# A change to a kernel

A Trainium2 kernel in raw Bass. Each change is traced through the code before it is run; then its result is given, and at the end why.

## The inputs

From the reference program:

~~~python
kernel_name = 'mk_perceiver_d1_seqx_r2_e72c59'
~~~

The reference program's inputs, by name, type and shape:

~~~text
x: float32 [8, 64, 512]
ctx_1024: float32 [8, 1601, 512]
L0_xattn_Wq1: float32 [16, 512, 32]
L0_xattn_Wk1: float32 [16, 512, 32]
L0_xattn_Wv1: float32 [16, 512, 32]
L0_xattn_bv1: float32 [16, 32]
L0_xattn_Wq2: float32 [16, 512, 32]
L0_xattn_Wk2: float32 [16, 512, 32]
L0_xattn_Wv2: float32 [16, 512, 32]
L0_xattn_bv2: float32 [16, 32]
L0_xattn_g1: float32 [512]
L0_xattn_be1: float32 [512]
L0_xattn_g2: float32 [512]
L0_xattn_be2: float32 [512]
L0_xattn_g3: float32 [512]
L0_xattn_be3: float32 [512]
L0_xattn_Wf1: float32 [512, 2048]
L0_xattn_bf1: float32 [2048]
L0_xattn_Wf2: float32 [2048, 512]
L0_xattn_bf2: float32 [512]
L0_attn_Wq: float32 [512, 512]
L0_attn_Wk: float32 [512, 512]
L0_attn_Wv: float32 [512, 512]
L0_attn_conv_q: float32 [512, 4]
L0_attn_conv_k: float32 [512, 4]
L0_attn_conv_v: float32 [512, 4]
L0_attn_Wb: float32 [512, 4]
L0_attn_Wdec: float32 [512, 4]
L0_attn_Wmix: float32 [512, 4]
L0_attn_conv_mix: float32 [4, 4]
L0_attn_mix_bias: float32 [4]
L0_attn_rms_w: float32 [128]
L0_attn_Wo: float32 [512, 512]
L0_ffn_Wg: float32 [512, 8]
L0_ffn_bg: float32 [8]
L0_ffn_W1: float32 [8, 512, 2048]
L0_ffn_W2: float32 [8, 512, 2048]
L0_ffn_W3: float32 [8, 2048, 512]
~~~

## The kernel

This version passes the check below. Parts that the changes do not touch are left out, as marked.

~~~python
from contextlib import ExitStack
import numpy as np
import concourse.bass as bass
import concourse.mybir as mybir
F32 = mybir.dt.float32
F32R = mybir.dt.float32r
U32 = mybir.dt.uint32
ALU = mybir.AluOpType
ACT = mybir.ActivationFunctionType
AX = mybir.AxisListType
P = 128
B, S, D = 8, 64, 512
TOK = B * S
NT = TOK // P
# ... lines 15 to 22 left out
CT = -(-CTX // P)
LAST = CTX - (CT - 1) * P
EPS = 1e-5
MASKED = -3.0e38
HID = 2048
NH = HID // P
GH = 4
NEXP = 8
CAP = int(TOK / NEXP * 1.25)
TAPS = 4
def build(nc, a, out, debug=None):
    ctx = ExitStack()
    sems = {}
    def sem(name):
        if name not in sems:
            sems[name] = ctx.enter_context(nc.semaphore(name))
        return sems[name]
# ... lines 40 to 42 left out
    sc = ctx.enter_context(nc.psum_tensor("sc", [P, 4, 512], F32))
    ring = [ctx.enter_context(nc.psum_tensor(f"ring{i}", [P, 512], F32)) for i in range(3)]
    pv = ctx.enter_context(nc.psum_tensor("pv", [P, 512], F32))
    bank = [sc[:, 0, :], sc[:, 1, :], sc[:, 2, :], sc[:, 3, :], ring[0][:, :], ring[1][:, :], ring[2][:, :], pv[:, :]]
    ident = at("ident", 0, [P, P])
    ones = at("ones", 512, [P, P])
    stat = at("stat", 1024, [P, NT, 6])
    mv = at("mv", 1152, [P, NT, 2])
    rstd = at("rstd", 1216, [P, NT])
    mhalf = at("mhalf", 1248, [P, 64])
# ... lines 53 to 58 left out
    xa = at("xa", 4096, [P, NT, D])
    R = 12288
# ... lines 61 to 77 left out
    bv2 = at("bv2", V0 + 72992, [P, D])
    half_out = at("half_out", V0 + 75040, [P, NP // 2, E])
    xin = at("xin", K0, [P, NT, D])
# ... lines 81 to 88 left out
    bv1 = at("bv1", K0 + 69888, [P, D])
    g1 = at("g1", K0 + 71936, [P, D])
    be1 = at("be1", K0 + 73984, [P, D])
# ... lines 92 to 94 left out
    sa = at("sa", K0 + 100608, [P, NT, D])
    qb1 = at("qb1", R + 8192, [P, B, NP, P])
# ... lines 97 to 108 left out
            instruction.then_inc(self.sem, 1)
            self.eng.wait_ge(self.sem, self.n)
    def over_tiles(v, n=NT):
# ... lines 112 to 130 stand in the diff
            sp.dma_start(w_in[i][:, :, :], w_dram(name)).then_inc(sem(f"{name}_loaded"), 16)
        for dst, name in ((bv1, "bv1"), (g1, "g1"), (be1, "be1")):
            sp.dma_start(dst[:, :], row_dram(name)).then_inc(sem("self_rows_loaded"), 16)
        sp.dma_start(bv2[:, :], row_dram("bv2")).then_inc(sem("self_rows_loaded"), 16)
        for dst, name in ((wq2, "wq2"), (wk2, "wk2"), (wv2, "wv2")):
            sp.dma_start(dst[:, :, :], w_dram(name)).then_inc(sem("w2_loaded"), 16)
    def pool_self(pool, link):
        link(pool.memset(ident[:, :], 0.0))
# ... lines 139 to 156 stand in the diff
            dve.wait_ge(sem("turned"), 1)
            dve.tensor_copy(nT[:, c, :], bank[c]).then_inc(sem("turned_copied"), 1)
        dve.wait_ge(sem("qb1_zeroed"), 1)
        for c in range(NC):
            dve.wait_ge(sem("self_proj_done"), c + 1)
            for g in (0, 1):
                dve.tensor_scalar(qb1[32 * g:32 * g + 32, :, 2 * c + g // 2, (g % 2) * S:(g % 2) * S + S],
                                  bank[c][32 * g:32 * g + 32, :].rearrange("p (b s) -> p b s", b=B),
# ... lines 165 to 171 left out
        def scores(b):
# ... lines 173 to 177 left out
            link(dve.tensor_tensor(rows, bank[k].rearrange("p (h t) -> p h t", h=NP), over_tiles(mask[:, :], NP), ALU.add))
            link(dve.tensor_reduce(nmax[:, k, :], rows, AX.X, ALU.max, negate=True))
            dve.tensor_tensor(rows, rows, over_width(nmax[:, k, :], S), ALU.add).then_inc(sem("s1_ready"), 1)
        def rest(b):
            k, r = b % 2, slice((b % 2) * S, (b % 2) * S + S)
            dve.wait_ge(sem("p1_ready"), b + 1)
            link(dve.tensor_reduce(esum[:, k, :], p1[:, k, :].rearrange("p (h t) -> p h t", h=NP), AX.X, ALU.add))
# ... lines 185 to 188 left out
            for odd in (0, 1):
                q = slice(odd * S, odd * S + S)
                dve.tensor_tensor(sa[r, b // 2, :].rearrange("p (n h e) -> p n h e", n=NP, h=2)[:, :, odd, :],
                                  bank[6 + k][q, :].rearrange("p (n h e) -> p n h e", n=NP, h=2)[:, :, odd, :],
                                  over_width(rinv[q, k, :], E), ALU.mult).then_inc(sem("sa_written"), 1)
        dve.wait_ge(sem("mask_ready"), 2)
        scores(0)
        for b in range(B):
# ... lines 197 to 211 stand in the diff
        dve.wait_ge(sem("w2_high"), 1)
        dve.tensor_tensor(wk_l[:, :, :], wk2[:, :, :], wk_h[:, :, :].bitcast(F32), ALU.subtract).then_inc(sem("w2_low"), 1)
        dve.wait_ge(sem("w2_high"), 2)
        dve.tensor_tensor(wv_l[:, :, :], wv2[:, :, :], wv_h[:, :, :].bitcast(F32), ALU.subtract).then_inc(sem("w2_low"), 1)
    def act_self(act):
# ... lines 217 to 220 left out
        for c in range(NC):
            act.wait_ge(sem("self_proj_done"), c + 1)
            for g in (2, 3):
                act.mul(qb1[32 * g:32 * g + 32, :, 2 * c + g // 2, (g % 2) * S:(g % 2) * S + S],
                        bank[c][32 * g:32 * g + 32, :].rearrange("p (b s) -> p b s", b=B),
# ... lines 226 to 232 left out
        for b in range(B + 1):
            if b < B:
                k = b % 2
                act.wait_ge(sem("s1_ready"), b + 1)
                if b >= 2:
                    act.wait_ge(sem("pT1_done"), b - 1)
                    act.wait_ge(sem("sa_written"), 2 * (b - 1))
# ... lines 240 to 247 left out
        act.wait_ge(sem("o1_done"), B)
# ... lines 249 to 255 left out
    def pe_self(pe):
        pe.wait_ge(sem("ident_ready"), 1)
        for t in range(NT):
            pe.wait_ge(sem("n0_ready"), t + 1)
            for c in range(NC):
                m = pe.transpose(bank[c][:, t * P:(t + 1) * P], xa[:, t, c * P:(c + 1) * P], ident[:, :])
        m.then_inc(sem("turned"), 1)
        pe.wait_ge(sem("turned_copied"), 4)
        for i, (name, b0) in enumerate((("wq1", 0), ("wk1", 4))):
# ... lines 265 to 285 left out
        for b in range(B):
            k, r = b % 2, slice((b % 2) * S, (b % 2) * S + S)
            if b + 1 < B:
# ... lines 289 to 299 left out
            if b >= 2:
                pe.wait_ge(sem("sa_written"), 2 * (b - 1))
            for p in range(NP):
# ... lines 303 to 310 stand in the diff
        pe.wait_ge(sem("turned_copied"), 8)
        pe.wait_ge(sem("w2_loaded"), 48)
        for j in range(NC):
# ... lines 314 to 316 left out
    PROJ = []
# ... lines 318 to 321 left out
    QUART = -(-CT // 4)
    JOBS = PROJ + [("p", p, q) for p in range(NP) for q in range(QUART)]
    NJ = len(JOBS)
    FIRST_P = len(PROJ)
    LAST_K = max(k for k, j in enumerate(PROJ) if j[0] == "k")
    EARLY = FIRST_P - 2
# ... lines 328 to 354 left out
    def sp_cross(sp, b0, i, first=False):
        b = b0 + 2 * i
        for g in range(NG):
            k, w = (b0 + g) % 2, min(G, CTX - g * G)
            if not (first and g < 2):
# ... lines 360 to 362 left out
    def dve_queries(dve, b0, i):
        b = b0 + 2 * i
        dve.wait_ge(sem("qT_ready"), NC)
        for k in range(12):
# ... lines 367 to 369 left out
            src = qT[own, :, bass.ds(b * S, S)]
            def place(v, r):
                return v[r, :, :].rearrange("p (c h) w -> p c h w", h=2)[:, :, g // 2, (g % 2) * S:(g % 2) * S + S]
            if k < 8:
                dve.tensor_scalar(place(qb_h, own if k < 4 else other), src, 1.0, None, ALU.mult)\
                   .then_inc(sem("queries_ready"), 1)
            else:
                dve.wait_ge(sem("queries_ready"), 12 * b + g + 1)
                dve.tensor_tensor(place(qb_l, own), src, place(qb_h, own).bitcast(F32), ALU.subtract)\
                   .then_inc(sem("queries_ready"), 1)
    def pe_cross(pe, b0, i, first=False):
        b = b0 + 2 * i
        J = NJ * b
        def claim(k):
            if k >= 3:
                pe.wait_ge(sem("job_low"), J + k - 2)
            elif k == 0 and not first:
# ... lines 387 to 409 left out
        def scores(p, half):
# ... lines 411 to 413 left out
            if not (first and p == 0):
# ... lines 415 to 420 left out
        def transposes(p, quarters):
            for q in quarters:
                pe.wait_ge(sem("prob_ready"), 2 * (NP * b + p) + 1 + q // 2)
                k = FIRST_P + QUART * p + q
                claim(k)
                for t in range(4 * q, min(4 * q + 4, CT)):
                    r = tile_rows(t)
                    m = pe.transpose(ring[k % 3][0:r, (t % 4) * P:(t % 4 + 1) * P], prob[:, t * P:t * P + r], ident[:, :])
                m.then_inc(sem("job_done"), 1)
        def outputs(p):
            if p == NP // 2:
                pe.wait_ge(sem("cross_summed"), 4 * b + 2)
            elif p == 0 and not first:
# ... lines 434 to 436 left out
            for t in range(CT):
                r = tile_rows(t)
                if t % 4 == 0:
                    pe.wait_ge(sem("job_low"), J + FIRST_P + QUART * p + t // 4 + 1)
# ... lines 441 to 446 left out
        if first:
# ... lines 448 to 450 left out
        scores(0, 0)
        scores(0, 1)
# ... lines 453 to 462 stand in the diff
    def split_ready(eng, b0, i, g, first=False):
        b = b0 + 2 * i
        k = (b0 + g) % 2
        eng.wait_ge(sem(f"ctx_loaded{k}"), 16 * loads_before(b0, i, g))
        if not (first and g < 2):
            J = NJ * b + last_job(g - 2) + 1 if g >= 2 else NJ * (b - 1) + last_job(NG - 2 + g) + 1
            eng.wait_ge(sem("job_done"), J)
    def act_split(act, b0, i, g, first=False):
        k, w = (b0 + g) % 2, group_width(g)
        split_ready(act, b0, i, g, first)
        act.copy(x_h[:, k, :, 0:w], raw[:, k, :, 0:w]).then_inc(sem("ctx_high"), 1)
    def dve_split(dve, b0, i, g, first=False):
# ... lines 475 to 477 left out
        dve.tensor_tensor(x_l[:, k, :, 0:w], raw[:, k, :, 0:w], x_h[:, k, :, 0:w].bitcast(F32), ALU.subtract)\
           .then_inc(sem("ctx_low"), 1)
    def act_cross(act, b0, i, first=False, last=False):
        b = b0 + 2 * i
        J = NJ * b
        def high(k):
            act.wait_ge(sem("job_done"), J + k + 1)
            for src, hi, _ in job_views(k):
                ins = act.copy(hi, src)
            ins.then_inc(sem("job_high"), 1)
        if first:
# ... lines 489 to 496 left out
        for p in range(NP):
            act.wait_ge(sem("max_ready"), NP * b + p + 1)
            if p >= 1:
                act.wait_ge(sem("job_done"), J + FIRST_P + QUART * p)
# ... lines 501 to 504 left out
            if p == 0:
                for k in range(EARLY, FIRST_P):
                    high(k)
            for k in range(FIRST_P + QUART * p, FIRST_P + QUART * (p + 1)):
# ... lines 509 to 515 stand in the diff
            dve.wait_ge(sem("job_high"), J + k + 1)
            for src, hi, lo in job_views(k):
                ins = dve.tensor_tensor(lo, src, hi.bitcast(F32), ALU.subtract)
            ins.then_inc(sem("job_low"), 1)
        if first:
            dve.wait_ge(sem("queries_zeroed"), 1)
            dve_queries(dve, b0, i)
            dve_split(dve, b0, i, 0, True)
            dve_split(dve, b0, i, 1, True)
        for g in range(NG - 2):
# ... lines 526 to 531 stand in the diff
            lo, hi = HALVES[half]
            dve.wait_ge(sem("scores_done"), 2 * (NP * b + p) + half + 1)
            dve.tensor_reduce(hmax[:, half:half + 1], sc[:, :, :].rearrange("p n w -> p (n w)")[:, lo:hi], AX.X,
# ... lines 535 to 540 left out
        def write_outputs(half):
            n = slice(half * (NP // 2), (half + 1) * (NP // 2))
            total, inverse = esum[:, b0 % 2, n], rinv[:, b0 % 2, n]
            dve.tensor_tensor(total, total, esum_b[:, b0 % 2, n], ALU.add).then_inc(sem("inverse_ready"), 1)
# ... lines 545 to 551 left out
            for odd in (0, 1):
                q = slice(odd * S, odd * S + S)
                dve.wait_ge(sem("cross_copied"), 4 * b + 2 * half + odd + 1)
                dve.tensor_tensor(half_out[q, :, :], parts[q, :, 1, odd, :], half_out[q, :, :], ALU.add)\
# ... lines 556 to 561 left out
                                  over_width(rinv[q, b0 % 2, n], E), ALU.mult).then_inc(sem("cross_written"), 1)
        maximum(0, 0)
        maximum(0, 1)
# ... lines 565 to 578 stand in the diff
                dve_split(dve, b0 + 1, i, p - 1)
        if not last:
            dve_queries(dve, b0 + 1, i)
# ... lines 582 to 584 left out
        dve.tensor_tensor(xa[r, t, :], xa[r, t, :], cat[r, :], ALU.add).then_inc(sem("cross_added"), 1)
    def batches(eng, step, **ends):
        step(eng, 0, 0, first=True)
        with eng.Fori(0, (B - 2) // 2) as i:
            step(eng, 1, i)
            step(eng, 2, i)
        step(eng, B - 1, 0, **ends)
    rows4 = at("rows4", R, [P, 4, D])
    bf2 = at("bf2", R + 8192, [P, D])
    bf1 = at("bf1", R + 10240, [P, NH])
    wf1 = at("wf1", R + 16384, [P, NC, HID])
    wf2 = at("wf2", R + 49152, [P, NH, D])
    hid = at("hid", R + 81920, [P, NH, TOK])
    xT = at("xT", R + 114688, [P, NC, TOK])
    tmp = at("tmp", R + 122880, [P, NT, D])
    xres = at("xres", R + 131072, [P, NT, D])
    def sp_ffn(sp):
        sp.wait_ge(sem("queries_ready"), 12 * B)
        for i, name in enumerate(("g2", "be2", "g3", "be3")):
            sp.dma_start(rows4[:, i, :], row_dram(name)).then_inc(sem("ffn_rows_loaded"), 16)
        sp.wait_ge(sem("job_done"), NJ * (B - 1) + FIRST_P)
        sp.dma_start(wf1[:, :, :], w_dram("wf1")).then_inc(sem("wf1_loaded"), 16)
        sp.wait_ge(sem("scores_done"), 2 * NP * B)
        sp.dma_start(bf2[:, :], row_dram("bf2")).then_inc(sem("ffn_rows_loaded"), 16)
        sp.dma_start(bf1[:, :], a["bf1"]).then_inc(sem("ffn_rows_loaded"), 16)
        sp.dma_start(wf2[:, :, :], w_dram("wf2")).then_inc(sem("wf2_loaded"), 16)
# ... lines 611 to 618 stand in the diff
    def copy_turned(eng, copy, n, chunks, dst):
# ... lines 620 to 655 stand in the diff
        for m in range(0, NH, 2):
            act.wait_ge(sem("hid_done"), m + 1)
            act.activation(hid[:, m, :], bank[4 + m % 4], ACT.Relu, bias=bf1[:, m:m + 1]).then_inc(sem("hid_ready_a"), 1)
    def pe_ffn(pe):
        pe_turn(pe, xa, "xb_ready")
        pe.wait_ge(sem("turned_copied"), 12)
        pe.wait_ge(sem("wf1_loaded"), 16)
        for m in range(NH):
# ... lines 664 to 668 left out
        pe.wait_ge(sem("wf2_loaded"), 16)
        pe.wait_ge(sem("hid_ready_v"), NH // 2)
# ... lines 671 to 677 stand in the diff
    kf = at("kf", R + 81920, [P, GH, TOK])
    qf = at("qf", R + 90112, [P, GH, TOK])
    vf = at("vf", R + 98304, [P, GH, TOK])
# ... lines 681 to 727 left out
    def pool_masks(pool, link):
        pool.wait_ge(sem("outputs_done"), NP * B)
# ... lines 730 to 732 left out
        link(pool.affine_select(out=Z[:, 0, :], in_=Z[:, 0, :], compare_op=ALU.is_gt, fill=0.0, base=0,
                                pattern=[[-1, P]], channel_multiplier=1))
        link(pool.affine_select(out=Z[:, 1, :], in_=Z[:, 1, :], compare_op=ALU.is_gt, fill=0.0, base=0,
                                pattern=[[1, P]], channel_multiplier=-1))
        def between(dst, z, lo, hi):
            link(pool.tensor_scalar(dst, z, float(lo), None, ALU.is_ge))
            link(pool.tensor_scalar(incl[:, :], z, float(hi), None, ALU.is_ge))
            link(pool.tensor_tensor(dst, dst, incl[:, :], ALU.subtract))
# ... lines 741 to 745 left out
        link(pool.tensor_tensor(incl[:, :], Z[:, 1, :], incl[:, :], ALU.subtract))
        link(pool.tensor_tensor(incl[:, :], incl[:, :], ident[:, :], ALU.add))
# ... lines 748 to 758 left out
        return v[:, 4 * t:4 * t + 4, :].rearrange("p m w -> p (m w)")
    def four3(v, t):
        return v[:, 4 * t:4 * t + 4, :]
# ... lines 762 to 768 stand in the diff
        pool.wait_ge(sem("norms_summed"), 1)
        link(pool.tensor_tensor(norms[:, :, :].rearrange("p a m -> p (a m)"), norms[:, :, :].rearrange("p a m -> p (a m)"),
                                mhalf[:, 0:2 * NM], ALU.pow))
        pool.tensor_tensor(scal[:, 0, :], norms[:, 0, :], norms[:, 0, :], ALU.mult).then_inc(sem("norms_ready"), 1)
        for l in range(1, len(LEVELS)):
# ... lines 774 to 779 left out
            for t in range(NT):
                pool.tensor_tensor(four3(nT_s, t), four3(nT_all, t), over_tiles(masks[:, l, :], 4), ALU.mult)\
                    .then_inc(sem("level_ready"), 1)
# ... lines 783 to 791 stand in the diff
        for i, g in enumerate((beta, gamma)):
            dve.wait_ge(sem("gate_tanh"), i + 1)
            dve.tensor_scalar(g[:, :], g[:, :], 0.5, 0.5, ALU.mult, ALU.add).then_inc(sem("gates_ready"), 1)
        logit = bank[6][0:GH, :].rearrange("p (b s) -> p b s", b=B)
        mix3 = mixr[:, :].rearrange("p (b s) -> p b s", b=B)
        dve.wait_ge(sem("gates_done"), 3)
        link(dve.tensor_scalar(mix3, logit, cmix[:, TAPS - 1:TAPS], None, ALU.mult))
        for k in range(1, TAPS):
            ins = dve.scalar_tensor_tensor(mix3[:, :, k:S], logit[:, :, 0:S - k], cmix[:, TAPS - 1 - k:TAPS - k],
                                           mix3[:, :, k:S], ALU.mult, ALU.add)
# ... lines 802 to 805 left out
        dve.scalar_tensor_tensor(mixr[:, :], trow[:, :], 1.0, mixr[:, :], ALU.add, ALU.mult).then_inc(sem("mix_silu"), 1)
        dve.wait_ge(sem("mix_tanh"), 2)
        dve.tensor_scalar(mixr[:, :], trow[:, :], 0.5, 0.5, ALU.mult, ALU.add).then_inc(sem("gates_ready"), 1)
        def dst(n):
            return feats[n // NC][:, n % NC, :]
        for n in range(NPROJ + 2):
            if n < NPROJ:
                x3 = bank[n % 4].rearrange("p (b s) -> p b s", b=B)
                y3 = dst(n).rearrange("p (b s) -> p b s", b=B)
                dve.wait_ge(sem("first_tap"), n + 1)
                for k in range(1, TAPS):
                    ins = dve.scalar_tensor_tensor(y3[:, :, k:S], x3[:, :, 0:S - k],
                                                   conv[:, n // NC, n % NC, TAPS - 1 - k:TAPS - k], y3[:, :, k:S],
                                                   ALU.mult, ALU.add)
# ... lines 820 to 822 left out
            if 1 <= n <= NPROJ:
                m = n - 1
                dve.wait_ge(sem("tanh_first"), m + 1)
                ins = dve.scalar_tensor_tensor(dst(m), th[:, m, :], 1.0, dst(m), ALU.add, ALU.mult)
                ins.then_inc(sem("silu_first" if m < 2 * NC else "values_ready"), 1)
            if 2 <= n < 2 * NC + 2:
                m = n - 2
                dve.wait_ge(sem("tanh_second"), m + 1)
                dve.scalar_tensor_tensor(dst(m), th[:, m, :], 1.0, dst(m), ALU.add, ALU.mult)\
                   .then_inc(sem("feature_ready"), 1)
        for h in range(GH):
# ... lines 834 to 836 left out
            dve.scalar_tensor_tensor(four(ybuf, h), bank[h], 1.0, vf[:, h, :], ALU.subtract, ALU.mult)\
# ... lines 838 to 841 left out
            dve.tensor_tensor_scan(ema[:, h, :], four(tbuf, h), four(ybuf, h), 0.0, ALU.mult, ALU.subtract)\
# ... lines 843 to 846 left out
        dve.tensor_scalar(norms[:, :, :].rearrange("p a m -> p (a m)"), bank[6][:, 0:2 * NM], 16e-6, None, ALU.add)\
# ... lines 848 to 854 left out
        link(dve.tensor_scalar(scal[:, 2, :], mt, -1.0, 1.0, ALU.mult, ALU.add))
# ... lines 856 to 868 left out
        link(dve.tensor_tensor(tbuf[:, :, :], nT_s[:, :, :], over_tiles(mask1[:, :], NM), ALU.mult))
        link(dve.tensor_tensor(xm[:, :, :], over_tiles(ident[:, :], NM), tbuf[:, :, :], ALU.subtract))
        dve.wait_ge(sem("nT_ready"), NT)
        link(dve.tensor_tensor(tbuf[:, :, :], nT_all[:, :, :], over_tiles(masks[:, 0, :], NM), ALU.mult))
        dve.tensor_tensor(xmT[:, :, :], over_tiles(ident[:, :], NM), tbuf[:, :, :], ALU.subtract).then_inc(sem("xm_started"), 1)
        for t in range(NT):
            dve.wait_ge(sem("qk_done"), t + 1)
            dve.tensor_tensor(four3(qk, t), bank3(t), over_tiles(incl[:, :], 4), ALU.mult).then_inc(sem("qk_ready"), 1)
        dve.wait_ge(sem("xm_started"), 1)
        for l in range(1, len(LEVELS) - 1):
            for t in range(NT):
                n = NT * (l - 1) + t
                if l < len(LEVELS) - 2:
                    dve.wait_ge(sem("w_done"), n + 1)
                    dve.tensor_tensor(four(xm, t), four(xm, t), bank[4 + t % 2], ALU.subtract).then_inc(sem("xm_ready"), 1)
                dve.wait_ge(sem("wT_done"), n + 1)
                dve.tensor_tensor(four(xmT, t), four(xmT, t), bank[6 + t % 2], ALU.subtract).then_inc(sem("xmT_ready"), 1)
# ... lines 886 to 891 left out
        for t in range(NT):
            dve.wait_ge(sem("r2_done"), t + 1)
            dve.tensor_tensor(four(rbuf, t), four(rbuf, t), bank[t], ALU.subtract).then_inc(sem("u_ready"), 1)
        for t in range(NT):
# ... lines 896 to 899 left out
            link(dve.tensor_tensor(four(ybuf, t), four(ybuf, t), four(tbuf, t), ALU.add))
        link(dve.tensor_tensor(tbuf[:, :, :], ybuf[:, :, :], ybuf[:, :, :], ALU.mult))
        link(dve.tensor_reduce(norms[:, 0, :], tbuf[:, :, :], AX.X, ALU.add))
        dve.tensor_scalar(norms[:, 0, :], norms[:, 0, :], 1.0 / P, EPS, ALU.mult, ALU.add).then_inc(sem("mean_square"), 1)
        dve.wait_ge(sem("rms_ready"), 1)
        link(dve.tensor_tensor(ybuf[:, :, :], ybuf[:, :, :], over_width(norms[:, 0, :], P), ALU.mult))
        dve.tensor_tensor(ybuf[:, :, :], ybuf[:, :, :], over_tiles(rmsw[:, :], NM), ALU.mult).then_inc(sem("mixed_ready"), 1)
        for c in (0, 1):
            dve.wait_ge(sem("turned"), 5)
            dve.tensor_copy(kf[:, c, :], bank[c]).then_inc(sem("turned_copied"), 1)
# ... lines 910 to 915 stand in the diff
            act.wait_ge(sem("gates_done"), i + 1)
            act.activation(g[:, :], bank[4 + i][0:GH, :], ACT.Tanh, scale=0.5).then_inc(sem("gate_tanh"), 1)
        act.wait_ge(sem("mix_conv"), 1)
# ... lines 919 to 922 left out
        def src(n):
            return feats[n // NC][:, n % NC, :]
        act.wait_ge(sem("delta_small_loaded"), 16 * 9)
        for n in range(NPROJ + 2):
            if n < NPROJ:
                act.wait_ge(sem("proj_done"), n + 1)
                act.activation(src(n), bank[n % 4], ACT.Copy, scale=conv[:, n // NC, n % NC, TAPS - 1:TAPS])\
                   .then_inc(sem("first_tap"), 1)
            if 1 <= n <= NPROJ:
                act.wait_ge(sem("conv_done"), n)
                act.activation(th[:, n - 1, :], src(n - 1), ACT.Tanh, scale=0.5).then_inc(sem("tanh_first"), 1)
            if 2 <= n < 2 * NC + 2:
                act.wait_ge(sem("silu_first"), n - 1)
                act.activation(th[:, n - 2, :], src(n - 2), ACT.Tanh, scale=0.25).then_inc(sem("tanh_second"), 1)
# ... lines 937 to 949 left out
            act.copy(four(ybuf, t), bank[4 + t]).then_inc(sem("c_ready"), 1)
        for c in (2, 3):
# ... lines 952 to 958 stand in the diff
        for i in range(3):
            for c in range(NC):
# ... lines 961 to 992 left out
        def turn(b0, t, src, done):
            for m in range(4 * t, 4 * t + 4):
                k = pe.transpose(bank[b0][:, level_matrix(m)], src(m), ident[:, :])
# ... lines 996 to 1061 left out
    HH = HID // 2
    NG2 = NH // 2
    PERIOD = 4
    place = [16384, 32768, 49152, 65536, 114688, 131072, 98304, 81920]
    w12 = [at(f"w12_{k}", R + place[k], [P, NC, HH]) for k in range(NS)]
    w3 = [at(f"w3_{k}", R + place[k], [P, NH // 2, D]) for k in range(NS)]
# ... lines 1068 to 1071 left out
    n2 = at("n2", R + 147456, [P, NT, D])
# ... lines 1073 to 1076 left out
    hT = at("hT", R + 192512, [P, NH, CAP])
# ... lines 1078 to 1085 left out
    first = at("first", M0 + 1376, [P, NT, NEXP])
# ... lines 1087 to 1093 left out
    def sp_experts(sp):
        freed = {4: ("r1_done", NT), 5: ("o_done", NT), 6: ("ema_turned", NT), 7: ("wo_done", NT)}
        for n in range(NPIECE * NEXP):
            e, j, k = n // NPIECE, n % NPIECE, n % NS
            if n == 0:
                sp.wait_ge(sem("ffn_done"), NT)
# ... lines 1100 to 1103 left out
            if j < 4:
                src = a["ew1" if j % 2 == 0 else "ew2"][e, :, (j // 2) * HH:(j // 2 + 1) * HH]
                sp.dma_start(w12[k][:, :, :], src.rearrange("(c p) n -> p c n", p=P)).then_inc(sem(f"piece_loaded{k}"), 16)
            else:
                src = a["ew3"][e, (j - 4) * HH:(j - 3) * HH, :]
                sp.dma_start(w3[k][:, :, :], src.rearrange("(c p) n -> p c n", p=P)).then_inc(sem(f"piece_loaded{k}"), 16)
    def pool_experts(pool, link):
        pool.wait_ge(sem("turned"), 5)
        link(pool.memset(upper[:, :], 1.0))
        link(pool.affine_select(out=upper[:, :], in_=upper[:, :], compare_op=ALU.is_ge, fill=0.0, base=0,
                                pattern=[[1, P]], channel_multiplier=-1))
        link(pool.iota(topi[:, :, :].rearrange("p t k -> p (t k)")[:, 0:NEXP], pattern=[[1, NEXP]], base=0, channel_multiplier=0))
# ... lines 1116 to 1129 stand in the diff
        link(dve.tensor_tensor(logit[:, :, :], bank[4][:, 0:NT * NEXP].rearrange("p (t e) -> p t e", t=NT),
                               over_tiles(bg[:, :]), ALU.add))
        dve.wait_ge(sem("iotas_ready"), 1)
# ... lines 1133 to 1135 left out
        dve.tensor_tensor(rw[:, 1, :], top[:, :, 1], top[:, :, 0], ALU.subtract).then_inc(sem("margin_ready"), 1)
        link(dve.tensor_copy(topf[:, :, :], topi[:, :, :]))
        link(dve.tensor_tensor(first[:, :, :], over_tiles(iotae[:, :]), over_width(topf[:, :, 0], NEXP), ALU.is_equal))
        link(dve.tensor_tensor(second[:, :, :], over_tiles(iotae[:, :]), over_width(topf[:, :, 1], NEXP), ALU.is_equal))
        dve.tensor_tensor(chosen[:, :, :], first[:, :, :], second[:, :, :], ALU.add).then_inc(sem("chosen_ready"), 1)
        dve.wait_ge(sem("margin_exp"), 1)
        link(dve.tensor_scalar(rw[:, 0, :], rw[:, 1, :], 1.0, None, ALU.add))
        link(dve.reciprocal(rw[:, 0, :], rw[:, 0, :]))
        link(dve.tensor_tensor(rw[:, 1, :], rw[:, 1, :], rw[:, 0, :], ALU.mult))
        link(dve.tensor_tensor(first[:, :, :], first[:, :, :], over_width(rw[:, 0, :], NEXP), ALU.mult))
        link(dve.tensor_tensor(second[:, :, :], second[:, :, :], over_width(rw[:, 1, :], NEXP), ALU.mult))
        link(dve.tensor_tensor(weight[:, :, :], first[:, :, :], second[:, :, :], ALU.add))
# ... lines 1148 to 1151 left out
        link(dve.tensor_scalar(pos[:, :, :], pos[:, :, :], -1.0, None, ALU.add))
        dve.tensor_tensor(slots[:, :, :], over_tiles(iotac[:, :], NT * NEXP),
# ... lines 1154 to 1162 left out
        for e in range(0, NEXP, 2):
            dve.wait_ge(sem("scat_turned"), e + 1)
            dve.tensor_copy(scat[0:CAP, e, :], bank[e][0:CAP, :]).then_inc(sem("scat_ready_v"), 1)
# ... lines 1166 to 1172 stand in the diff
            for c in range(NC):
                k = pe.matmul(bank[4][:, t * NEXP:(t + 1) * NEXP], n2T[:, c, t * P:(t + 1) * P], wg[:, c, :],
                              start=c == 0, stop=c == NC - 1)
# ... lines 1176 to 1184 left out
        for c in range(NC):
            for h in range(2):
                for t in range(NT):
                    k = pe.matmul(bank[c + 4 * h][:, 0:half * CAP], n2[:, t, c * P:(c + 1) * P],
# ... lines 1189 to 1201 left out
        for c in range(NC):
            for t in range(NT):
                pe.matmul(bank[c][:, t * P:(t + 1) * P], xa[:, t, c * P:(c + 1) * P], ident[:, :], start=t == 0, stop=False,
                          skip_group_check=True)
        def hidden(e0, i, g):
            e = e0 + PERIOD * i
            pe.wait_ge(sem("hidden_ready"), NG2 * e + g + (7 if g < 2 else 6))
            half = g // (NG2 // 2)
            places = [(NPIECE * e0 + 2 * half + w) % NS for w in (0, 1)]
            if g % (NG2 // 2) == 0:
                for w in (0, 1):
                    pe.wait_ge(sem(f"piece_loaded{places[w]}"), 16 * (3 * i + (NPIECE * e0 + 2 * half + w) // NS + 1))
# ... lines 1214 to 1216 left out
                    for c in range(NC):
                        k = pe.matmul(bank[4 + g % 3][:, (2 * w + m) * CAP:(2 * w + m + 1) * CAP], w12[places[w]][:, c, f:f + P],
                                      disp[:, c, bass.ds(e * CAP, CAP)], start=c == 0, stop=c == NC - 1)
# ... lines 1220 to 1228 stand in the diff
                k = pe.matmul(bank[7][0:CAP, :], hT[:, f, :], w3[n % NS][:, f % (NH // 2), :], start=f == 0, stop=f == NH - 1)
                if f == NH // 2 - 1:
                    k.then_inc(sem("pieces_used"), 5)
                if f == NH - 1:
                    k.then_inc(sem("down_done"), 1)
        def scatter(e0, i):
            e = e0 + PERIOD * i
            pe.wait_ge(sem("eout_ready"), e + 2)
            for c in range(NC):
                k = pe.matmul(bank[c], eout[:, c * P:(c + 1) * P], scat[:, bass.ds(e, 1), :].rearrange("p e t -> p (e t)"),
                              start=False, stop=False, skip_group_check=True)
            k.then_inc(sem("pieces_used"), 1)
        with pe.Fori(0, NEXP // PERIOD) as i:
# ... lines 1242 to 1249 stand in the diff
                k = pe.transpose(bank[4 + t % 4][:, c * P:(c + 1) * P], yT[:, c, t * P:(t + 1) * P], ident[:, :])
            k.then_inc(sem("y_turned"), 1)
    def act_experts(act):
# ... lines 1253 to 1264 left out
        act.copy(rstd[:, :], rstd[:, :]).then_inc(sem("eout_ready"), 1)
        with act.Fori(0, NEXP // PERIOD) as i:
            for e0 in range(PERIOD):
                e = e0 + PERIOD * i
                for g in range(NG2):
                    act.wait_ge(sem("hidden_done"), NG2 * e + g + 1)
# ... lines 1271 to 1277 left out
    def dve_experts_loop(dve):
        with dve.Fori(0, NEXP // PERIOD) as i:
            for e0 in range(PERIOD):
                e = e0 + PERIOD * i
                for g in range(NG2):
                    n = NG2 * e + g
                    dve.wait_ge(sem("hidden_tanh"), n + 1)
                    dve.scalar_tensor_tensor(eth[:, g % 3, :], eth[:, g % 3, :], 1.0, bank[4 + g % 3][:, 0:2 * CAP],
                                             ALU.add, ALU.mult).then_inc(sem("gate_ready"), 1)
                    dve.wait_ge(sem("gate_ready"), n + 1)
                    dve.tensor_tensor(hT[:, 2 * g:2 * g + 2, :].rearrange("p f s -> p (f s)"), eth[:, g % 3, :],
                                      bank[4 + g % 3][:, 2 * CAP:4 * CAP], ALU.mult).then_inc(sem("hidden_ready"), 1)
# ... lines 1290 to 1292 left out
        for t in range(NT):
            dve.wait_ge(sem("y_turned"), t + 1)
            dve.tensor_copy(xa[:, t, :], bank[4 + t % 4]).then_inc(sem("result_ready"), 1)
    @block.sync
    def _(sp):
        sp_self(sp)
        batches(sp, sp_cross)
# ... lines 1300 to 1302 left out
        for t in range(NT):
            sp.wait_ge(sem("result_ready"), t + 1)
            sp.dma_start(out_dram[:, t, :], xa[:, t, :]).then_inc(sem("out_written"), 16)
        sp.wait_ge(sem("out_written"), 16 * NT)
    @block.gpsimd
    def _(pool):
        link = Chain(pool, "pool_chain")
        pool_self(pool, link)
# ... lines 1311 to 1326 stand in the diff
        dve_experts_loop(dve)
    @block.scalar
    def _(act):
        act_self(act)
        batches(act, act_cross, last=True)
# ... lines 1332 to 1335 left out
    def _(pe):
        pe_self(pe)
        batches(pe, pe_cross)
# ... lines 1339 to 1341 left out
def kernel(**inputs):
# ... lines 1343 to 1349 left out
    for name in ("bv1", "bv2", "g1", "be1", "g2", "be2", "g3", "be3", "bf2"):
# ... lines 1351 to 1353 left out
    arrays["bf1"] = get("L0_xattn_bf1").reshape(NH, P).T
# ... lines 1355 to 1369 left out
    out = nc.dram_tensor("out", (B, S, D), F32, kind="ExternalOutput").ap()
# ... lines 1371 to 1373 left out
~~~

## The check

Each version is built for the chip and then run in the instruction-level simulator with its race detector on. The run must end, and the outputs must be finite and agree with the reference within bounds. A version can fail by a data race, a semaphore race, a deadlock, NaN or inf, wrong values, a read of memory that it has not written, or a refusal by the build. The simulator fills memory that was never written with NaN and refuses most reads of bytes that still belong to an earlier tile. The race detector takes semaphore waits and drains, with what follows from them, as order. Queue order serves between TensorE's matmuls and transposes, except in the row-tile case below; on another engine it does not order a compute instruction's write after an earlier compute instruction's read, whatever the distance. It also counts as data races, when nothing orders them, two engines on one PSUM bank and 32-partition quadrant, reads included; two matmuls from different row tiles of one tiling mode into one bank and quadrant; and two Pool instructions in which different Q7 cores both read or both write the same 16 partitions, the cores being counted from each operand's start partition. A wait on an engine's compute instruction covers its earlier compute instructions. Most reads of SBUF or PSUM bytes last written under another tensor's name are refused, padding included.

## Change 1, to the kernel above

~~~diff
--- before.py
+++ after.py
@@ -112,19 +112,23 @@
         return v.unsqueeze(1).to_broadcast([v.shape[0], n, v.shape[1]])
     def over_width(v, w):
         return v.unsqueeze(2).to_broadcast([v.shape[0], v.shape[1], w])
-    def norm_stats(dve, link, src):
-        for t in range(NT):
-            link(dve.bn_stats(stat[:, t, :], src[:, t, :]))
-        for t in range(NT):
-            dve.bn_aggr(mv[:, t, :], stat[:, t, :]).then_inc(sem("variance_ready"), 1)
-    def norm_rstd(pool, link, n):
-        pool.wait_ge(sem("variance_ready"), NT * (n + 1))
-        link(pool.tensor_scalar(rstd[:, :], mv[:, :, 1], EPS, None, ALU.add))
-        pool.tensor_tensor(rstd[:, :], rstd[:, :], mhalf[:, 0:NT], ALU.pow).then_inc(sem("rstd_ready"), 1)
-    def norm_apply(dve, n, dst, src, t, sem_name=None):
-        if t == 0:
-            dve.wait_ge(sem("rstd_ready"), n + 1)
+    def norm_count(n, t):
+        return 3 * NT + 2 * t + n - 2 if n in (3, 4) else NT * n + t + 1
+    def norm_stats(dve, link, src, t):
+        link(dve.bn_stats(stat[:, t, :], src[:, t, :]))
+        dve.bn_aggr(mv[:, t, :], stat[:, t, :]).then_inc(sem("variance_ready"), 1)
+    def norm_rstd(pool, link, n, t):
+        pool.wait_ge(sem("variance_ready"), norm_count(n, t))
+        link(pool.tensor_scalar(rstd[:, t:t + 1], mv[:, t, 1:2], EPS, None, ALU.add))
+        pool.tensor_tensor(rstd[:, t:t + 1], rstd[:, t:t + 1], mhalf[:, 0:1], ALU.pow).then_inc(sem("rstd_ready"), 1)
+    def norm_apply(dve, n, dst, src, t):
+        dve.wait_ge(sem("rstd_ready"), norm_count(n, t))
         return dve.tensor_scalar(dst[:, t, :], src[:, t, :], mv[:, t, 0:1], rstd[:, t:t + 1], ALU.subtract, ALU.mult)
+    def norm_affine(dve, link, n, dst, src, t, gain, shift):
+        dve.wait_ge(sem("variance_ready"), norm_count(n, t))
+        link(dve.scalar_tensor_tensor(src[:, t, :], src[:, t, :], mv[:, t, 0:1], gain, ALU.subtract, ALU.mult))
+        dve.wait_ge(sem("rstd_ready"), norm_count(n, t))
+        return dve.scalar_tensor_tensor(dst[:, t, :], src[:, t, :], rstd[:, t:t + 1], shift, ALU.mult, ALU.add)
     def sp_self(sp):
         sp.dma_start(xin[:, :, :], x_dram).then_inc(sem("x_loaded"), 16)
         for i, name in enumerate(("wq1", "wk1", "wv1")):
@@ -139,18 +143,21 @@
         pool.affine_select(out=ident[:, :], in_=ident[:, :], compare_op=ALU.not_equal, fill=1.0, base=0,
                            pattern=[[-1, P]], channel_multiplier=1).then_inc(sem("ident_ready"), 1)
         link(pool.memset(mhalf[:, :], -0.5))
-        norm_rstd(pool, link, 0)
+        for t in range(NT):
+            norm_rstd(pool, link, 0, t)
         link(pool.memset(mask[:, :], 0.0))
         for i, half in enumerate((slice(0, S), slice(S, P))):
             pool.affine_select(out=mask[half, :], in_=mask[half, :], compare_op=ALU.is_ge, fill=MASKED, base=0,
                                pattern=[[-1, S]], channel_multiplier=1).then_inc(sem("mask_ready"), 1)
             pool.wait_ge(sem("mask_ready"), i + 1)
         pool.memset(ones[:, :], 1.0).then_inc(sem("ones_ready"), 1)
-        norm_rstd(pool, link, 1)
+        for t in range(NT):
+            norm_rstd(pool, link, 1, t)
     def dve_self(dve, link):
         dve.memset(qb1[:, :, :, :], 0.0).then_inc(sem("qb1_zeroed"), 1)
         dve.wait_ge(sem("x_loaded"), 16)
-        norm_stats(dve, link, xin)
+        for t in range(NT):
+            norm_stats(dve, link, xin, t)
         for t in range(NT):
             norm_apply(dve, 0, xa, xin, t).then_inc(sem("n0_ready"), 1)
         for c in (0, 1):
@@ -197,15 +204,16 @@
             if b + 1 < B:
                 scores(b + 1)
             rest(b)
-        dve.wait_ge(sem("sa_written"), 2 * B)
-        dve.wait_ge(sem("self_rows_loaded"), 64)
-        link(dve.tensor_tensor(sa[:, :, :], sa[:, :, :], over_tiles(bv1[:, :]), ALU.add))
-        link(dve.tensor_tensor(sa[:, :, :], sa[:, :, :], xa[:, :, :], ALU.add))
-        norm_stats(dve, link, sa)
-        for t in range(NT):
-            link(norm_apply(dve, 1, sa, sa, t))
-        link(dve.tensor_tensor(sa[:, :, :], sa[:, :, :], over_tiles(g1[:, :]), ALU.mult))
-        dve.tensor_tensor(xa[:, :, :], sa[:, :, :], over_tiles(be1[:, :]), ALU.add).then_inc(sem("xa_ready"), 1)
+            if b % 2:
+                t = b // 2
+                dve.wait_ge(sem("sa_written"), 2 * (b + 1))
+                if t == 0:
+                    dve.wait_ge(sem("self_rows_loaded"), 64)
+                    dve.wait_ge(sem("n0_ready"), NT)
+                link(dve.tensor_tensor(sa[:, t, :], sa[:, t, :], bv1[:, :], ALU.add))
+                link(dve.tensor_tensor(sa[:, t, :], sa[:, t, :], xa[:, t, :], ALU.add))
+                norm_stats(dve, link, sa, t)
+                norm_affine(dve, link, 1, xa, sa, t, g1[:, :], be1[:, :]).then_inc(sem("xa_ready"), 1)
         for c in (0, 1):
             dve.wait_ge(sem("turned"), 2)
             dve.tensor_copy(nT[:, c, :], bank[c]).then_inc(sem("turned_copied"), 1)
@@ -303,8 +311,8 @@
                 m = pe.matmul(bank[6 + k][:, p * S:(p + 1) * S], pT1[r, p * P:(p + 1) * P], v1[r, b // 2, p * S:(p + 1) * S],
                               start=True, stop=True)
             m.then_inc(sem("o1_done"), 1)
-        pe.wait_ge(sem("xa_ready"), 1)
-        for t in range(NT):
+        for t in range(NT):
+            pe.wait_ge(sem("xa_ready"), t + 1)
             for c in range(NC):
                 m = pe.transpose(bank[c][:, t * P:(t + 1) * P], xa[:, t, c * P:(c + 1) * P], ident[:, :])
         m.then_inc(sem("turned"), 1)
@@ -453,10 +461,10 @@
         for k in range(EARLY, FIRST_P):
             project(k)
         for p in range(NP):
-            transposes(p, (0, 1, 2))
+            transposes(p, (0, 1))
             if p + 1 < NP:
                 scores(p + 1, 0)
-            transposes(p, (3,))
+            transposes(p, (2, 3))
             if p + 1 < NP:
                 scores(p + 1, 1)
             outputs(p)
@@ -509,7 +517,7 @@
                 high(k)
             if p in (1, 2) and not last:
                 act_split(act, b0 + 1, i, p - 1)
-    def dve_cross(dve, b0, i, first=False, last=False):
+    def dve_cross(dve, b0, i, first=False, last=False, link=None):
         b = b0 + 2 * i
         J = NJ * b
         def low(k):
@@ -526,6 +534,8 @@
             for k in range(4 * g, 4 * g + 4):
                 low(k)
             dve_split(dve, b0, i, g + 2)
+            if last and g >= 2:
+                dve_x_b(dve, link, g - 2)
         for k in range(4 * (NG - 2), EARLY):
             low(k)
         def maximum(p, half):
@@ -565,14 +575,15 @@
         for k in range(EARLY, FIRST_P):
             low(k)
         for p in range(NP):
-            for q in range(QUART - 1):
+            for q in (0, 1):
                 low(FIRST_P + QUART * p + q)
             if p == NP // 2:
                 write_outputs(0)
             dve.wait_ge(sem("max_ready"), NP * b + p + 1)
             if p + 1 < NP:
                 maximum(p + 1, 0)
-            low(FIRST_P + QUART * (p + 1) - 1)
+            for q in (2, 3):
+                low(FIRST_P + QUART * p + q)
             if p + 1 < NP:
                 maximum(p + 1, 1)
             if p in (1, 2) and not last:
@@ -611,8 +622,8 @@
         sp.wait_ge(sem("outputs_done"), NP * B)
         sp.dma_start(xres[:, :, :], x_dram).then_inc(sem("xres_loaded"), 16)
     def pe_turn(pe, src, ready):
-        pe.wait_ge(sem(ready), 1)
-        for t in range(NT):
+        for t in range(NT):
+            pe.wait_ge(sem(ready), t + 1)
             for c in range(NC):
                 m = pe.transpose(bank[c][:, t * P:(t + 1) * P], src[:, t, c * P:(c + 1) * P], ident[:, :])
         m.then_inc(sem("turned"), 1)
@@ -620,36 +631,33 @@
         eng.wait_ge(sem("turned"), n + 1)
         for c in chunks:
             copy(dst[:, c, :], bank[c]).then_inc(sem("turned_copied"), 1)
-    def pool_ffn(pool, link):
-        norm_rstd(pool, link, 2)
-        norm_rstd(pool, link, 3)
+    def dve_x_b(dve, link, t):
+        dve.wait_ge(sem("cross_added"), 2 * (t + 1))
+        if t == 0:
+            dve.wait_ge(sem("ffn_rows_loaded"), 64)
+        link(dve.tensor_tensor(xa[:, t, :], xa[:, t, :], bv2[:, :], ALU.add))
+        norm_stats(dve, link, xa, t)
+        norm_affine(dve, link, 2, xa, xa, t, rows4[:, 0, :], rows4[:, 1, :]).then_inc(sem("xb_ready"), 1)
     def dve_ffn(dve, link):
-        dve.wait_ge(sem("cross_added"), B)
-        dve.wait_ge(sem("ffn_rows_loaded"), 96)
-        link(dve.tensor_tensor(xa[:, :, :], xa[:, :, :], over_tiles(bv2[:, :]), ALU.add))
-        norm_stats(dve, link, xa)
-        for t in range(NT):
-            link(norm_apply(dve, 2, xa, xa, t))
-        link(dve.tensor_tensor(xa[:, :, :], xa[:, :, :], over_tiles(rows4[:, 0, :]), ALU.mult))
-        dve.tensor_tensor(xa[:, :, :], xa[:, :, :], over_tiles(rows4[:, 1, :]), ALU.add).then_inc(sem("xb_ready"), 1)
+        dve_x_b(dve, link, NT - 1)
         copy_turned(dve, dve.tensor_copy, 2, (0, 1), xT)
         dve_xor(dve, link)
+        dve.wait_ge(sem("ffn_rows_loaded"), 96)
         for m in range(1, NH, 2):
             dve.wait_ge(sem("hid_done"), m + 1)
             dve.tensor_scalar(hid[:, m, :], bank[4 + m % 4], bf1[:, m:m + 1], 0.0, ALU.add, ALU.max)\
                .then_inc(sem("hid_ready_v"), 1)
-        dve.wait_ge(sem("xb_ready"), 1)
+        dve.wait_ge(sem("xb_ready"), NT)
+        dve.wait_ge(sem("xres_loaded"), 16)
         link(dve.tensor_tensor(xa[:, :, :], xa[:, :, :], over_tiles(bf2[:, :]), ALU.add))
         for t in range(NT):
             dve.wait_ge(sem("ffn_done"), t + 1)
-            link(dve.tensor_tensor(tmp[:, t, :], bank[t], xa[:, t, :], ALU.add))
-        norm_stats(dve, link, tmp)
-        for t in range(NT):
-            link(norm_apply(dve, 3, tmp, tmp, t))
-        link(dve.tensor_tensor(tmp[:, :, :], tmp[:, :, :], over_tiles(rows4[:, 2, :]), ALU.mult))
-        link(dve.tensor_tensor(tmp[:, :, :], tmp[:, :, :], over_tiles(rows4[:, 3, :]), ALU.add))
-        dve.wait_ge(sem("xres_loaded"), 16)
-        link(dve.tensor_tensor(xa[:, :, :], tmp[:, :, :], xres[:, :, :], ALU.add))
+            link(dve.tensor_tensor(tmp[:, t, :], bank[4 + t], xa[:, t, :], ALU.add))
+            norm_stats(dve, link, tmp, t)
+            link(norm_affine(dve, link, 3, tmp, tmp, t, rows4[:, 2, :], rows4[:, 3, :]))
+            link(dve.tensor_tensor(xa[:, t, :], tmp[:, t, :], xres[:, t, :], ALU.add))
+            norm_stats(dve, link, xa, t)
+            norm_apply(dve, 4, tmp, xa, t).then_inc(sem("n1_ready"), 1)
     def act_ffn(act):
         copy_turned(act, act.copy, 2, (2, 3), xT)
         act.wait_ge(sem("ffn_rows_loaded"), 96)
@@ -671,7 +679,7 @@
         pe.wait_ge(sem("hid_ready_a"), NH // 2)
         for t in range(NT):
             for m in range(NH):
-                k = pe.matmul(bank[t], hid[:, m, t * P:(t + 1) * P], wf2[:, m, :], start=m == 0, stop=m == NH - 1)
+                k = pe.matmul(bank[4 + t], hid[:, m, t * P:(t + 1) * P], wf2[:, m, :], start=m == 0, stop=m == NH - 1)
             k.then_inc(sem("ffn_done"), 1)
     NM = NT * GH
     LEVELS = (1, 2, 4, 8, 16, 32)
@@ -762,7 +770,9 @@
     def bank3(i):
         return bank[i].rearrange("p (m w) -> p m w", m=4)
     def pool_delta(pool, link):
-        norm_rstd(pool, link, 4)
+        for t in range(NT):
+            norm_rstd(pool, link, 3, t)
+            norm_rstd(pool, link, 4, t)
         for i, f in enumerate((kf, qf)):
             pool.wait_ge(sem("feature_ready"), NC * (i + 1))
             pool.tensor_tensor(th[:, 4 * i:4 * i + 4, :], f[:, :, :], f[:, :, :], ALU.mult).then_inc(sem("squares_ready"), 1)
@@ -783,9 +793,6 @@
         pool.wait_ge(sem("mean_square"), 1)
         pool.tensor_tensor(norms[:, 0, :], norms[:, 0, :], mhalf[:, 0:NM], ALU.pow).then_inc(sem("rms_ready"), 1)
     def dve_delta(dve, link):
-        norm_stats(dve, link, xa)
-        for t in range(NT):
-            norm_apply(dve, 4, tmp, xa, t).then_inc(sem("n1_ready"), 1)
         copy_turned(dve, dve.tensor_copy, 3, (0, 1), xT)
         dve.wait_ge(sem("delta_small_loaded"), 16 * 9)
         dve.tensor_scalar(hbias[:, :], mbias[:, :], 0.5, None, ALU.mult).then_inc(sem("hbias_ready"), 1)
@@ -910,6 +917,8 @@
         for t in range(NT):
             dve.wait_ge(sem("wo_done"), t + 1)
             link(dve.tensor_tensor(xa[:, t, :], xa[:, t, :], bank[4 + t], ALU.add))
+            norm_stats(dve, link, xa, t)
+            norm_apply(dve, 5, n2, xa, t).then_inc(sem("n2_ready"), 1)
     def act_delta(act):
         copy_turned(act, act.copy, 3, (2, 3), xT)
         for i, g in enumerate((beta, gamma)):
@@ -952,7 +961,6 @@
             act.wait_ge(sem("turned"), 5)
             act.copy(kf[:, c, :], bank[c]).then_inc(sem("turned_copied"), 1)
     def pe_delta(pe):
-        pe.wait_ge(sem("n1_ready"), NT)
         pe_turn(pe, tmp, "n1_ready")
         pe.wait_ge(sem("turned_copied"), 16)
         pe.wait_ge(sem("delta_small_loaded"), 16 * 9)
@@ -1116,14 +1124,12 @@
         link(pool.tensor_copy(iotae[:, :], topi[:, :, :].rearrange("p t k -> p (t k)")[:, 0:NEXP]))
         link(pool.iota(hT[:, 0, :].bitcast(U32), pattern=[[1, CAP]], base=0, channel_multiplier=0))
         pool.tensor_copy(iotac[:, :], hT[:, 0, :].bitcast(U32)).then_inc(sem("iotas_ready"), 1)
-        norm_rstd(pool, link, 5)
+        for t in range(NT):
+            norm_rstd(pool, link, 5, t)
         pool.memset(scat[:, :, :], 0.0).then_inc(sem("scat_zeroed"), 1)
         pool.wait_ge(sem("scat_turned"), NEXP)
         pool.memset(eout[:, :], 0.0).then_inc(sem("zeros_ready"), 1)
     def dve_experts(dve, link):
-        norm_stats(dve, link, xa)
-        for t in range(NT):
-            norm_apply(dve, 5, n2, xa, t).then_inc(sem("n2_ready"), 1)
         copy_turned(dve, dve.tensor_copy, 5, (0, 1), n2T)
         dve.wait_ge(sem("delta_small_loaded"), 16 * 9)
         dve.wait_ge(sem("router_product"), 1)
@@ -1166,7 +1172,6 @@
         dve.wait_ge(sem("zeros_ready"), 1)
         dve.memset(stat[:, :, :], 0.0).then_inc(sem("hidden_ready"), NG2)
     def pe_experts(pe):
-        pe.wait_ge(sem("n2_ready"), NT)
         pe_turn(pe, n2, "n2_ready")
         pe.wait_ge(sem("turned_copied"), 24)
         for t in range(NT):
@@ -1220,9 +1225,10 @@
             k.then_inc(sem("hidden_done"), 1)
         def down(e0, i):
             e = e0 + PERIOD * i
-            pe.wait_ge(sem("hidden_ready"), NG2 * (e + 2))
             pe.wait_ge(sem("eout_ready"), e + 1)
             for f in range(NH):
+                if f % 2 == 0:
+                    pe.wait_ge(sem("hidden_ready"), NG2 * (e + 1) + f // 2 + 1)
                 n = NPIECE * e0 + 4 + f // (NH // 2)
                 if f % (NH // 2) == 0:
                     pe.wait_ge(sem(f"piece_loaded{n % NS}"), 16 * (3 * i + n // NS + 1))
@@ -1242,8 +1248,10 @@
             for e0 in range(PERIOD):
                 for g in range(NG2):
                     hidden(e0, i, g)
+                    if g == 0 and e0 > 0:
+                        scatter(e0 - 1, i)
                 down(e0, i)
-                scatter(e0, i)
+            scatter(PERIOD - 1, i)
         pe.wait_ge(sem("yT_ready"), 4)
         for t in range(NT):
             for c in range(NC):
@@ -1311,16 +1319,16 @@
         pool.wait_ge(sem("o1_done"), B)
         pool.memset(qb_h[:, :, :].bitcast(U32), 0)
         pool.memset(qb_l[:, :, :].bitcast(U32), 0).then_inc(sem("queries_zeroed"), 1)
-        norm_rstd(pool, link, 2)
+        for t in range(NT):
+            norm_rstd(pool, link, 2, t)
         pool_masks(pool, link)
-        norm_rstd(pool, link, 3)
         pool_delta(pool, link)
         pool_experts(pool, link)
     @block.vector
     def _(dve):
         link = Chain(dve, "dve_chain")
         dve_self(dve, link)
-        batches(dve, dve_cross, last=True)
+        batches(dve, dve_cross, last=True, link=link)
         dve_ffn(dve, link)
         dve_delta(dve, link)
         dve_experts(dve, link)
~~~

### Trace

1. The hunks in order.
 - Norm helpers: per-tile statistics, rstd and apply, a new `norm_count`, and a fused `norm_affine`. They touch `stat`, `mv`, `rstd`, `variance_ready`, `rstd_ready`.
 - Self block: norm 1 moves into the `b` loop, and `xa_ready` now counts 4.
 - `pe_self`: waits `xa_ready` per tile, banks 0 to 3.
 - `pe_cross` and `dve_cross`: quarters split 2+2 instead of 3+1.
 - `dve_cross`: `dve_x_b` runs inside the last batch; `link` is passed.
 - FFN: per-tile waits in `pe_turn`, output banks 4 to 7, norms 3 and 4 interleaved.
 - Delta and experts: norm 4 moves up into FFN, norm 5 moves up to the `wo` adds, with `n2` written there.
 - Expert loop: `down` waits per pair, `scatter` delayed behind the next expert's first `hidden`.
 - Pool block: calls of `norm_rstd` rearranged.

2. Do the counts match the production order? `norm_count` gives 1..4, 5..8 and 9..12 for n=0,1,2. For n=3 it gives 13, 15, 17, 19, and for n=4 it gives 14, 16, 18, 20. For n=5 it gives 21..24. DVE produces tile by tile: norms 3 and 4 alternate in `dve_ffn`, and Pool alternates them in `pool_delta`. Pool runs norm 2 for all tiles, then `pool_masks`, then 3/4, then 5. `variance_ready` is raised only by compute instructions of DVE and `rstd_ready` only by compute instructions of Pool, so no wait on them can be met by different increments.

3. Are `stat`, `mv` and `rstd` reused safely? In FFN tile 0, `bn_aggr` raises `variance_ready` to 13, and `norm_affine` waits for 13 before reading `mv`. Its first operation is linked, and the second is linked by the caller. The second statistics pass therefore starts with all earlier reads finished. Pool's write of `rstd[:, 0:1]` for n=4 waits for 14, a DVE increment after the linked read. `norm_apply` waits only on `rstd_ready`, but Pool reached that through `variance_ready`. Operands are `[P,1]` fp32 scalars and `[P,D]` rows in SBUF, legal for DVE; Pool touches no PSUM.

4. Self block, b=1: `rest(1)` brings `sa_written` to 4, and the wait is `2 * (b + 1)` = 4. Four row loads make 64. `xa[:, 0, :]` is overwritten while PE may still transpose it? DVE already waited `turned` 1 for the first copies. At b=7 the wait is 16 and `xa_ready` reaches 4. Pool reaches norm 1 after `ones`, which needs nothing from this loop.

5. PE may now transpose tile 0 into banks 0 to 3 while DVE is still at `rest(7)`. Are those banks still read? Scores of b=7 sit in `bank[1]`; DVE's read precedes `s1_ready`, then ACT's exponent, then the transposed copy PE needs before its last output matmul. DVE's late read is `bank[6 + k]`, a different bank. The intermediate banks' lines are left out, but PE's use of `pT1` depends on their evacuation.

6. Quarters: PE now issues T0, T1, scores(p+1,0), T2, T3, scores(p+1,1). DVE does low q0, q1, maximum(p+1,0), low q2, q3, maximum(p+1,1). With k0 the first job of p, T2 claims need low of k0-1 and T3 needs low of k0, both before DVE's wait for scores. DVE's low q2 needs ACT's high q2, which needs T2, after scores(p+1,0), which DVE does not block. No cycle.

7. Formerly T2 waited for the second half of `prob` before scores(p+1,0); now only half 0 is sure. `1 + q // 2` places quarters 0 and 1, 1024 columns or two banks, in half 0. ACT reading half 1 is then on other banks. The waits inside `scores` are partly left out, but scores(0,0) of a later batch has no transpose of its own p before it and takes the same guarded branch. The write in maximum(p+1,1) falls after low q2 and q3, hence after ACT finished exponent p.

8. `dve_x_b` in the last batch runs for g = 2 .. NG-3, tile g-2. Tiles 0 to 2 require NG=7, and `dve_ffn` adds tile 3. The definition of NG is left out. `QUART` is 4, as the old `(0, 1, 2)` and `(3,)` show, so CT is 13 to 16. Nothing printed contradicts 7, but nothing printed fixes it either.

9. Can the wait `ffn_rows_loaded` 64 hang? SP must leave `sp_cross` first. Its reload waits are left out. If they guard `raw` by the splits, group 6 needs split 4, and at g=2 DVE has done `dve_split(..., g + 2)`, group 4, before `dve_x_b`. ACT's split 4 needs jobs of group 2 only, and PE can run to job 14 with `job_low` at 12. Then `queries_ready` 12*B is already met by the previous batch, so the four row DMAs go out. Could `bf2` count toward 64? It is issued after the final `scores_done`, which needs DVE beyond this wait. So 64 means the four rows.

10. Rows complete? `cross_added` at 2, 4, 6 means batches 0 to 5, while batch 7 still adds only into tile 3. `link` is a live Chain only in the last call, which is outside `Fori`.

11. FFN banks: output moves to banks 4 to 7. PE waits all `hid_ready_v` and `hid_ready_a`, so readers are finished. `pe_turn(tmp)` then writes banks 0 to 3 while DVE reads 4 to 7; banks 0 to 3 were emptied before `turned_copied` 12. In-place `bf2` on `xa` follows `turned` 3. Gate matmuls into banks 4 to 6 follow `turned_copied` 16, after all four DVE reads. `xres_loaded` and row 96 are waited before use.

12. Norm 5 early: DVE waits `rstd_ready` 21 inside the `wo` loop. Pool has to pass `turned` 5, given before the `wo` product, then only its own iotas; `scat` comes later. No cycle. `n2` at R+147456 to R+155648 is now written while later `wo` matmuls run. What lay there in the delta stage is left out; the printed expert slots end at R+147456, and the printed FFN and delta addresses do not reach it.

13. Expert loop. `hidden_ready` starts at 8, and pair g of expert e gives 8(e+1)+g+1, exactly the new wait with f//2=g. For f=14 it is 8e+16, the old full value. `hT` for e+1 is rewritten only after `hidden_done` of e+1, behind `down(e)` on PE.

14. Delayed `scatter(e-1)`: `eout_ready` e+1 comes from ACT after `down_done`, independent of `hidden(e,0)`. `hidden(e,0)` needs pieces 6e and 6e+1, whose slots held 6e-8 and 6e-7, the last two of expert e-2, freed by the +5 in down(e-2) and the +1 of scatter(e-2), at the latest during e-1. `pieces_used` still goes +5, +1. The last scatter closes each `Fori` trip, before `down(0)` of the next. `eout` is overwritten only after the next `down_done`, behind the scatter.

15. Nothing printed fails. The open points are NG, the unseen SP waits, and the bytes under `n2`. The riskiest new access is `dve_x_b` reading `rows4` in the last batch, closed by `dve.wait_ge(sem("ffn_rows_loaded"), 64)`. The forecast is a pass; were it wrong, a race on a left-out overlay or a hang would be likeliest.

Verdict before the run: it passes the check (chance of passing: 80 in 100).

### Result

The version passed the check.

## Why change 1 passed

A near version failed with a data race:

~~~text
PsumBankConflict: PSUM bank conflict (core 0): PE WRITE(sc) and the earlier DVE READ(sc) both use PSUM bank 1, partitions 0-31, and nothing orders them: the earlier instruction is DVE instruction #1227 and engine PE is only synchronized with DVE instructions through #1226.
Prior Instruction I-2590 : DVE TensorTensor wait:S[ffn_done]>=2 out=[dt.float32@tmp_106_set+512:[[2048, 128], [1, 512]]] in=[dt.float32@sc_set+512:[[2048, 128], [1, 512]], dt.float32@xa_61_set+512:[[2048, 128], [1, 512]]] op=AluOpType.add  update:S[dve_chain]++1
[cut]
~~~

From that version to this one:

~~~diff
--- before.py
+++ after.py
@@ -653,5 +653,5 @@
         for t in range(NT):
             dve.wait_ge(sem("ffn_done"), t + 1)
-            link(dve.tensor_tensor(tmp[:, t, :], bank[t], xa[:, t, :], ALU.add))
+            link(dve.tensor_tensor(tmp[:, t, :], bank[4 + t], xa[:, t, :], ALU.add))
             norm_stats(dve, link, tmp, t)
             link(norm_affine(dve, link, 3, tmp, tmp, t, rows4[:, 2, :], rows4[:, 3, :]))
@@ -680,5 +680,5 @@
         for t in range(NT):
             for m in range(NH):
-                k = pe.matmul(bank[t], hid[:, m, t * P:(t + 1) * P], wf2[:, m, :], start=m == 0, stop=m == NH - 1)
+                k = pe.matmul(bank[4 + t], hid[:, m, t * P:(t + 1) * P], wf2[:, m, :], start=m == 0, stop=m == NH - 1)
             k.then_inc(sem("ffn_done"), 1)
     NM = NT * GH
~~~

The fragile place is the FFN output. DVE now raises `n1_ready` for each tile inside the loop that reads the FFN output, and `pe_turn` needs only `pe.wait_ge(sem(ready), t + 1)`. After tile 0, PE may therefore write its transposes into `bank[0]` to `bank[3]` while DVE still has tiles 1 to 3 to evacuate.

In this version those tiles lie in `bank[4 + t]`, so the two engines use different banks. The banks are free beforehand through the full `hid_ready_v` and `hid_ready_a` waits. They are refilled only after `turned_copied` 16, which needs DVE copies that follow its four reads.

The near version kept `bank[t]` in both lines. Its message names PE's write and DVE's add waiting for `ffn_done>=2`, with output `tmp` at +512: tile 1 in bank 1. PE was ordered through #1226, likely the `norm_apply` that raised `n1_ready` to 1, and the add is the next one, #1227.

The kernel before the change also used `bank[t]`, but `pe.wait_ge(sem("n1_ready"), NT)` held every transpose until DVE was done.

The deciding rule is in the message and in the Trainium skill's PSUM page: two engines on one bank and quadrant need an order, reads included. The near version on a chip: not run.

The trace in hindsight. Step 11 decided it: "`pe_turn(tmp)` then writes banks 0 to 3 while DVE reads 4 to 7", together with the `turned_copied` 16 wait for the refill. 

Step 7 placed 1024 columns in half 0 although `HALVES` is not printed. Step 8 could not fix NG. Step 9 rested on SP waits that are left out, and step 12 on an unseen delta overlay under `n2`.

The pass settles these for the simulator: `xb_ready` has to reach NT, so tiles 0 to 2 ran and NG is at least 7; a larger NG would make DVE wait there for `cross_added` 8, which it raises itself only later, so NG is 7. No hang and no race on `n2` appeared.

To carry over. When one wait for all tiles becomes a wait per tile, check that the banks the consumer starts to write are not those from which the producer still reads its later tiles.
